# A change to a kernel

A Trainium2 kernel in Tile for eight cores. Each change is traced through the code before it is run; then its result is given, and at the end why.

## The inputs

From the reference program:

~~~python
kernel_name = 'mk_adaln_d1_jaxref_r4_3e8f2e'
~~~

The reference program's inputs, by name, type and shape, before any split over the cores:

~~~text
L0_attn_x: bfloat16 [4, 512, 512]
L0_attn_Wxproj: bfloat16 [257, 512]
L0_attn_Winproj: bfloat16 [128, 512]
L0_attn_Woutproj: bfloat16 [512, 128]
L0_attn_conv_w: bfloat16 [512, 1, 4]
L0_attn_conv_b: bfloat16 [512]
L0_attn_A_log: bfloat16 [128]
L0_attn_D: bfloat16 [512]
L0_ffn_w_router: bfloat16 [2, 512]
L0_ffn_w_fc: bfloat16 [2, 2048, 512]
L0_ffn_w_proj: bfloat16 [2, 512, 2048]
L0_c: bfloat16 [4, 512]
L0_wmod: bfloat16 [512, 3072]
~~~

## The kernel

This version passes the check below. Parts that the changes do not touch are left out, as marked.

~~~python
import numpy as np
import concourse.bass as bass
import concourse.tile as tile
from concourse import mybir
from concourse.kernels.custom_comms.mesh import tile_mesh_alltoall_device
from concourse.libnrt import PhysicalAddress, get_dma_mask_from_physical
F32 = mybir.dt.float32
BF16 = mybir.dt.bfloat16
F16 = mybir.dt.float16
I32 = mybir.dt.int32
AF = mybir.ActivationFunctionType
ALU = mybir.AluOpType
ET = mybir.EngineType
L, D, S, H = 512, 512, 128, 2048
T = 256
DT = D // 128
HT = H // 128
BLK = 32
NS = 256 + BLK
NC = 384
XB = 128 - BLK
EPS = 1e-5
HM_SCALE = 1.0 / 64
PIECES = ((0, 2, 0, 256), (0, 1, 256, 512), (1, 2, 256, 512))
def input_shard_spec():
    b = ("core_a", "core_b")
    return {"L0_attn_x": (b, None, None), "L0_wmod": (None, b + ("hbm",))}
def kernel(tc, ins, outs):
# ... lines 29 to 35 left out
    V, A, G, P, SP = nc.vector, nc.scalar, nc.gpsimd, nc.tensor, nc.sync
# ... lines 37 to 40 left out
    ):
        def psum(shape, dt=F32, name="ps"):
            return ps.tile(shape, dt, tag="bank", name=name)
        def st(shape, dt, name):
            return sb.tile(shape, dt, name=name)
        res = [st([128, j1 - j0, hi - lo], BF16, f"res{i}") for i, (j0, j1, lo, hi) in enumerate(PIECES)]
        every = [st([128, 8, j1 - j0, hi - lo], BF16, f"every{i}") for i, (j0, j1, lo, hi) in enumerate(PIECES)]
        with tc.manual_schedule(), nc.allow_non_contiguous_dma(reason="tiny vectors"):
# ... lines 49 to 66 left out
            ROWS = ((0, 0, 4, Wx[2 * S].rearrange("(k p) -> k p", p=128)),
# ... lines 68 to 74 left out
            def row_load(i):
                t, lo, hi, src = ROWS[i]
                SP.dma_start(out=rows[t][lo:hi, :], in_=src)
            def to_vecs(t):
                n = rows[t].shape[0]
                pt = psum([128, 12], BF16, "pvec")
                P.transpose(pt[:, 0:n], rows[t][:], idb[0:n, 0:n])
                return lambda: V.tensor_copy(vecs[t][:], pt[:, 0:n])
            row_load(0)
            row_load(1)
            wfn = st([128, 4, D], BF16, "wfn")
            SP.dma_start(out=wfn[:], in_=w_fc[0, 0:512, :].rearrange("(n p) d -> p n d", p=128))
            tb = np.zeros((8, 128, 9), np.float32)
            for r in range(8):
# ... lines 89 to 95 left out
            for i in range(2, 5):
                row_load(i)
            wfT = st([128, 2, DT, H], BF16, "wfT")
            wpT = [st([128, 2, HT, 256], BF16, f"wpT{c}") for c in range(2)]
            wxT = st([128, DT, 2 * S], BF16, "wxT")
            winT = st([128, DT, S], BF16, "winT")
            def wf_load(e, lo, hi):
                SP.dma_start_transpose(out=wfT[:, e, :, lo:hi], in_=w_fc[e, lo:hi, :])
            def wpc(e, ht, lo, hi):
                return wpT[lo // 256][:, e, ht, lo % 256:(hi - 1) % 256 + 1]
            def wp_load(e, lo, hi):
                SP.dma_start_transpose(out=wpT[lo // 256][:, e, :, lo % 256:(hi - 1) % 256 + 1], in_=w_pj[e, lo:hi, :])
            silu_e = st([16, 128], F32, "silu_e")
            A.activation(silu_e[:], ct[:], AF.Exp, scale=-1.0)
            A.activation(silu_e[:], silu_e[:], AF.Ln, bias=1.0)
            A.activation(silu_e[:], silu_e[:], AF.Exp, scale=-1.0)
            warm = st([128, 512], BF16, "warm")
            V.memset(warm[:], 0.25)
            iota = st([128, 2, NC], F16, "iota")
            for j in range(2):
                for c0, c1, n, s0 in ((0, 128, 1, 0), (128, 256, 1, 128 + BLK), (256, NC, 128 // BLK, 128)):
                    G.iota(iota[:, j, c0:c1], pattern=[[0, n], [1, (c1 - c0) // n]], base=s0 - 128 * j,
                           channel_multiplier=-1, allow_small_or_imprecise_dtypes=True)
            tok = st([128, 2], F32, "tok")
            G.iota(tok[:], pattern=[[128, 2]], base=0, channel_multiplier=1, allow_small_or_imprecise_dtypes=True)
            nst = st([128, 2], F32, "nst")
            G.iota(nst[:], pattern=[[-128, 2]], base=NS, channel_multiplier=-1, allow_small_or_imprecise_dtypes=True)
            ones_h = st([128, 128], F16, "ones_h")
            G.memset(ones_h[:], 1.0)
            eps_t = st([128, 1], F32, "eps_t")
            G.memset(eps_t[:], EPS)
            ones_f = st([128, 128], F32, "ones_f")
            G.memset(ones_f[:], 1.0)
            mones = st([128, 128], F16, "mones")
            G.memset(mones[:], -1.0)
            zero = st([128, T], F32, "zero")
            G.memset(zero[:], 0.0)
            R = st([128, DT, 4], F16, "R")
            G.memset(R[:, :, 2], 1.0)
            G.memset(R[:, :, 3], 0.0)
            id16 = st([128, 128], F16, "id16")
            V.tensor_scalar(id16[:], iota[:, 0, 0:128], 0.0, None, ALU.is_equal)
            idb = st([128, 128], BF16, "idb")
            V.tensor_copy(idb[:], id16[:])
            po = [psum([128, D], F32, f"po{j}") for j in range(2)]
            small = psum([128, 16], F32, "small")
            def warmup(n, pt=po[1]):
                for i in range(n):
                    P.matmul(pt[:], warm[:, 0:128], warm[:], start=True, stop=True, skip_group_check=True)
            warmup(7)
            sc = st([128, 4, DT], F16, "sc")
            scr = st([16, 128], F16, "scr")
            msend = st([128, 8, 3], F32, "msend")
            mod = st([128, 8, 3], F32, "mod")
            modc = mod[:].rearrange("p r m -> p (r m)")
            sa_, ca_, ga_, sb_, cb_, gb_ = [modc[:, 4 * i:4 * i + 4] for i in range(6)]
            dk = [st([128, 4, 128], F16, f"dk{d}") for d in range(DT)]
            def taps(d, eng=V, ks=range(4)):
                for k in ks:
                    eng.tensor_scalar(dk[d][:, k, :], id16[:], cwf[:, d, k:k + 1], None, ALU.mult)
            cwf = st([128, DT, 4], F32, "cwf")
            A.copy(cwf[:], cw[:])
            def taps_a(d, ks):
                for k in ks:
                    A.activation(dk[d][:, k, :], id16[:], AF.Copy, scale=cwf[:, d, k:k + 1])
            taps_a(0, range(4))
            taps_a(2, (0, 1))
            tri = st([128, 2, 128], F16, "tri")
            trc = st([128, 128], F16, "trc")
            V.tensor_scalar(trc[:], iota[:, 0, 0:128], 0.0, -1.0, ALU.is_ge, ALU.mult)
            def tri_j(j):
                V.tensor_scalar(tri[:, j, :], id16[:], nst[:, j:j + 1], None, ALU.mult)
                V.tensor_add(tri[:, j, :], tri[:, j, :], trc[:])
            tri_j(0)
            V.tensor_mul(scr[:], silu_e[:], ct[:])
            pt16 = psum([128, 16], F16, "tpc")
            P.transpose(pt16[:], scr[:], id16[0:16, 0:16])
            tri_j(1)
            st6 = st([128, 3, 6], F32, "st6")
            mvq = st([3, 2], F32, "mvq")
            V.bn_stats(st6[0:3, 2, :], xq[:])
            V.tensor_copy(sc[:].rearrange("p b k -> p (b k)"), pt16[:])
            V.bn_aggr(mvq[:], st6[0:3, 2, :])
            warmup(1)
            pm = psum([128, 3, 4], F32, "pm")
            for m in range(3):
                for k in range(DT):
                    P.matmul(pm[:, m, :], wsh[:, k, m * 128:(m + 1) * 128], sc[:, :, k], start=k == 0, stop=k == DT - 1)
            xT = st([128, DT, T], BF16, "xT")
            ptx = psum([128, DT, T], BF16, "ptx")
            for d in range(DT):
                for j in range(2):
                    P.transpose(ptx[:, d, j * 128:(j + 1) * 128], xo[:, j, d * 128:(d + 1) * 128], idb[:])
            pwin = psum([128, DT, S], BF16, "pwin")
            for d in range(DT):
                P.transpose(pwin[:, d, :], winn[:, d * 128:(d + 1) * 128], idb[:])
            vec0 = to_vecs(0)
            warmup(6)
            for h in range(2):
                V.tensor_copy(msend[:, h::2, :], pm[:].rearrange("p m b -> p b m"))
            tile_mesh_alltoall_device(tc, mod[:], msend[:], replica_groups=[list(range(8))])
            SP.dma_start_transpose(out=wxT[:], in_=Wx[0:2 * S, :])
            wf_load(0, 512, 1280)
            wpn = st([128, H], BF16, "wpn")
            SP.dma_start(out=wpn[:], in_=w_pj[0, 0:128, :])
            n16 = st([128, 2, D], F16, "n16")
            nq = st([3, D], F16, "nq")
            mv1 = st([128, 2, 2], F32, "mv1")
            rs1 = st([128, 2], F32, "rs1")
            rsq = st([3, 1], F32, "rsq")
            V.bn_stats(st6[:, 0, :], xo[:, 0, :])
            V.bn_aggr(mv1[:, 0, :], st6[:, 0, :])
            vec0()
            V.bn_stats(st6[:, 1, :], xo[:, 1, :])
            V.bn_aggr(mv1[:, 1, :], st6[:, 1, :])
            def rstd(o, var, n=128):
                A.activation(o, var, AF.Ln, bias=eps_t[0:n, :])
                A.activation(o, o, AF.Exp, scale=-0.5)
            rstd(rsq[:], mvq[:, 1:2], 3)
            rstd(rs1[:, 0:1], mv1[:, 0, 1:2])
            A.copy(winT[:], pwin[:])
            rstd(rs1[:, 1:2], mv1[:, 1, 1:2])
            taps_a(2, (2, 3))
            V.tensor_scalar(n16[:, 0, :], xo[:, 0, :], mv1[:, 0, 0:1], rs1[:, 0:1], ALU.subtract, ALU.mult)
            V.tensor_scalar(nq[:], xq[:], mvq[:, 0:1], rsq[:], ALU.subtract, ALU.mult)
            ca1 = st([128, 4], F32, "ca1")
            V.tensor_scalar(ca1[:], ca_, 1.0, None, ALU.add)
            V.tensor_scalar(n16[:, 1, :], xo[:, 1, :], mv1[:, 1, 0:1], rs1[:, 1:2], ALU.subtract, ALU.mult)
            taps(3, G, (0, 1))
            wdr = st([128, DT, 128], BF16, "wdr")
            G.tensor_copy(wdr[:], wd.unsqueeze(2).to_broadcast([128, DT, 128]))
            taps(3, G, (2, 3))
            ptt = [psum([128, 2, T], F16, f"tp{i}") for i in range(2)]
            for j in range(2):
                for d in range(DT):
                    P.transpose(ptt[d % 2][:, d // 2, j * 128:(j + 1) * 128], n16[:, j, d * 128:(d + 1) * 128], id16[:])
            ptq = psum([128, DT, 4], F16, "tpq")
            for d in range(DT):
                P.transpose(ptq[:, d, 0:3], nq[:, d * 128:(d + 1) * 128], id16[0:3, 0:3])
            caf = st([128, 4], F32, "caf")
            V.tensor_scalar(caf[:], ca_, 1.0, flag, ALU.add, ALU.mult)
            saf = st([128, 4], F32, "saf")
            V.tensor_scalar(saf[:], sa_, flag, None, ALU.mult)
            hTa = st([128, DT, T + 4], F16, "hT")
            for d in range(DT):
                o, i = hTa[:, d, 3:3 + T], ptt[d % 2][:, d // 2, :]
                if d % 2 == 0:
                    V.tensor_scalar(o, i, ca1[:, d:d + 1], sa_[:, d:d + 1], ALU.mult, ALU.add)
                else:
                    A.activation(o, i, AF.Identity, scale=ca1[:, d:d + 1], bias=sa_[:, d:d + 1])
            hq = st([128, DT, 3], F32, "hq")
            V.tensor_mul(hq[:], ptq[:, :, 0:3], caf[:].unsqueeze(2).to_broadcast([128, DT, 3]))
            V.tensor_add(hTa[:, :, 0:3], hq[:], saf[:].unsqueeze(2).to_broadcast([128, DT, 3]))
            wdc = st([128, DT], F32, "wdc")
            G.tensor_sub(wdc[:], wrc[:, 1, :], wrc[:, 0, :])
            sb1 = st([128, 8], F32, "sb1")
            G.tensor_copy(sb1[:, 0:4], sb_)
            G.tensor_scalar(sb1[:, 4:8], cb_, 1.0, None, ALU.add)
            wrj = st([128, 2, DT], F32, "wrj")
            G.tensor_mul(wrj[:, 0, :], sb1[:, 4:8], wdc[:])
            G.tensor_mul(wrj[:, 1, :], sb1[:, 0:4], wdc[:])
            taps(1, G, (0, 1))
            sp_ = st([128, 2], F32, "sp_")
            V.tensor_reduce(sp_[:], wrj[:], mybir.AxisListType.X, ALU.add)
            gsrc = modc.rearrange("p (x y) -> p x y", y=12)[:, :, 8:12]
            g2 = st([128, 2, 4], F32, "g2")
            gab = st([128, 2, 4], F32, "gab")
            gtmp = st([128, 2, 4], F32, "gtmp")
            V.tensor_scalar(g2[:], gsrc, 2.0, None, ALU.mult)
            V.tensor_scalar(gab[:], gsrc, 0.0, 0.5, ALU.is_ge, ALU.subtract)
            V.scalar_tensor_tensor(gtmp[:], g2[:], -1.0, g2[:], ALU.mult, ALU.max)
            V.scalar_tensor_tensor(gab[:], gtmp[:], 0.5, gab[:], ALU.max, ALU.mult)
            ga, gcl = gab[:, 0, :], gab[:, 1, :]
            to_vecs(1)()
            taps(1, V, (2, 3))
            gas = st([128, DT], F32, "gas")
            G.tensor_scalar(gas[:], ga, 1.0 / HM_SCALE, None, ALU.mult)
            dg = st([128, DT], F32, "dg")
            G.tensor_mul(dg[:], ga, dv)
            wog = st([128, DT, S], F16, "wog")
            def wog_d(eng, d):
                eng.tensor_scalar(wog[:, d, :], wo[:, d, :], gas[:, d:d + 1], None, ALU.mult)
            wog_d(G, 0)
            wog_d(G, 1)
            xc = [st([128, T], F16, f"xc{d}") for d in range(DT)]
            pd = psum([128, T], F32, "pd")
            for d in range(DT):
                P.matmul(pd[:], wdr[:, d, :], hTa[:, d, 3:T + 3], start=d == 0, stop=d == DT - 1)
            pS = small[:, 0:2]
            P.matmul(pS, ones_f[:], sp_[:], start=True, stop=True, skip_group_check=True)
            u = st([128, T], F32, "u")
            A.activation(u[:], pd[:], AF.Abs)
            A.activation(u[:], u[:], AF.Exp, scale=-1.0)
            A.activation(u[:], u[:], AF.Ln, bias=1.0)
            a_neg = st([128, 1], F32, "a_neg")
            A.activation(a_neg[:], al, AF.Exp)
            def conv(d):
                pt = psum([128, T], F32, "conv")
                for k in range(4):
                    P.matmul(pt[:], dk[d][:, k, :], hTa[:, d, k:k + T], start=k == 0, stop=k == 3)
                if d == 3:
                    A.activation(xc[d][:], pt[:], AF.Identity, bias=cbf[:, d:d + 1])
                else:
                    V.tensor_scalar(xc[d][:], pt[:], cbf[:, d:d + 1], None, ALU.add)
            def proj(pt, w, i):
                for d in (0, 2, 3, 1):
                    P.matmul(pt[:], w[:, d, :], i(d), start=d == 0, stop=d == 1)
            own = lambda d: hTa[:, d, 3:T + 3]
            delta = st([128, T], F32, "delta")
            dA = st([128, T], F32, "dA")
            conv(0)
            S01 = st([128, 2], F32, "S01")
            V.tensor_copy(S01[:], pS)
            S0m = st([128, 1], F32, "S0m")
            V.tensor_scalar(S0m[:], S01[:, 0:1], -1.0 / D, None, ALU.mult)
            conv(2)
            wrp = st([128, DT], F32, "wrp")
            G.tensor_scalar(wrp[:], wrj[:, 0, :], S0m[:], None, ALU.add)
            G.tensor_copy(R[:, :, 0], wrp[:])
            G.tensor_sub(R[:, :, 1], wrp[:], R[:, :, 0])
            RD32 = st([128, DT, 2], F32, "RD32")
            RD = st([128, DT, 4], F16, "RD")
            G.tensor_mul(RD32[:, :, 0], wrp[:], dg[:])
            G.tensor_copy(RD32[:, :, 1], dg[:])
            G.tensor_copy(RD[:, :, 0::2], RD32[:])
            G.tensor_sub(RD[:, :, 1::2], RD32[:], RD[:, :, 0::2])
            gb_rep = st([128, DT, 128], F16, "gb_rep")
            G.tensor_copy(gb_rep[:], gcl.unsqueeze(2).to_broadcast([128, DT, 128]))
            V.scalar_tensor_tensor(delta[:], pd[:], 0.0, u[:], ALU.max, ALU.add)
            conv(3)
            conv(1)
            V.tensor_scalar(a_neg[:], a_neg[:], -1.0, None, ALU.mult)
            wog_d(V, 2)
            wog_d(V, 3)
            A.activation(dA[:], delta[:], AF.Exp, scale=a_neg[:])
            A.copy(xT[:], ptx[:])
            bup = st([128, T], F32, "bup")
            bu = st([128, T], F32, "bu")
            hs = st([128, T], F32, "hs")
            pB = psum([128, T], F32, "pB")
            proj(pB, wxT[:, :, 0:S], own)
            V.tensor_mul(bup[:], delta[:], pB[:])
            px = psum([128, T], F32, "px")
            proj(px, winT[:], lambda d: xc[d][:])
            V.tensor_mul(bu[:], px[:], bup[:])
            V.tensor_tensor_scan(hs[:], dA[:], bu[:], 0.0, ALU.mult, ALU.add)
            hsend = st([128, 8, 1], F32, "hsend")
            hrecv = st([128, 8, 1], F32, "hrecv")
            V.tensor_scalar(hsend[:, :, 0], who[:, 0, 0:8], hs[:, T - 1:T], None, ALU.mult)
            tile_mesh_alltoall_device(tc, hrecv[:], hsend[:], replica_groups=[list(range(8))])
            wf_load(0, 1280, 2048)
            wf_load(1, 0, 1024)
            wf_load(1, 1024, 2048)
            for p in ((0, 128, 256), (1, 0, 256), (0, 256, 512), (1, 256, 384), (1, 384, 512)):
                wp_load(*p)
            pC = psum([128, T], F32, "pC")
            proj(pC, wxT[:, :, S:2 * S], own)
            cum = st([128, T], F32, "cum")
            V.tensor_tensor_scan(cum[:], dA[:], zero[:], 1.0, ALU.mult, ALU.add)
            dD = st([128, DT, 128], F16, "dD")
            for d in range(DT):
                V.tensor_scalar(dD[:, d, :], id16[:], dg[:, d:d + 1], None, ALU.mult)
            cs = st([128, T], F32, "cs")
            A.activation(cs[:], pC[:], AF.Copy, scale=HM_SCALE)
            hml = st([128, T], F32, "hml")
            cm = st([128, T], F32, "cm")
            G.tensor_mul(hml[:], cs[:], hs[:])
# ... lines 363 to 365 left out
            G.tensor_mul(S0n[:, 0:1], S01[:, 1:2], S0n[:, 2:3])
            G.tensor_scalar(S0n[:, 1:2], S0n[:, 0:1], EPS, None, ALU.mult)
            G.tensor_scalar(S0n[:, 0:1], S0n[:, 0:1], -1.0, None, ALU.mult)
            pv = small[:, 4:8]
            for d in range(DT):
                P.matmul(pv, wog[:, d, :], R[:, d, :], start=d == 0, stop=d == DT - 1, skip_group_check=True)
            v0 = st([128, 4], F32, "v0")
            A.copy(v0[:], pv)
            v32 = st([128, 2], F32, "v32")
            V.tensor_add(v32[:], v0[:, 0::2], v0[:, 1::2])
            vv = st([128, 4], F16, "vv")
            V.tensor_copy(vv[:, 0::2], v32[:])
            V.tensor_sub(vv[:, 1::2], v32[:], vv[:, 0::2])
            qm = small[:, 8:12].rearrange("p (j q) -> p j q", j=2)
            def q_add(j, lhsT, rhs, start=False, stop=False):
                for k in range(2):
                    P.matmul(qm[:, j, :], lhsT, rhs[:, k::2], start=start and k == 0, stop=stop and k == 1, skip_group_check=True)
            for j in range(2):
                for d in range(DT):
                    q_add(j, xT[:, d, j * 128:(j + 1) * 128], R[:, d, :], start=d + j == 0)
                for d in range(DT):
                    q_add(j, xc[d][:, j * 128:(j + 1) * 128], RD[:, d, :])
            gbr = st([128, D], F32, "gbr")
            prow = psum([128, 512], F32, "row_gb")
            for d in range(DT):
                P.matmul(prow[:, d * 128:(d + 1) * 128], gb_rep[:, d, :], id16[:], start=True, stop=True, skip_group_check=True)
            A.copy(gbr[:], prow[:])
            for j in range(2):
                P.matmul(po[j][:], idb[:], xo[:, j, :], start=True, stop=False, skip_group_check=True)
            pw = psum([128, D], F16, "tpw")
            for d in range(DT):
                P.transpose(pw[:, d * 128:(d + 1) * 128], wog[:, d, :], id16[:])
            woT = st([128, D], F16, "woT")
            A.copy(woT[:], pw[:])
            def wf_group(d):
                pt = psum([128, 512], BF16, "tpwf")
                for n in range(4):
                    P.transpose(pt[:, n * 128:(n + 1) * 128], wfn[:, n, d * 128:(d + 1) * 128], idb[:])
                return lambda: A.copy(wfT[:, 0, d, 0:512], pt[:])
            wf0 = wf_group(0)
            wf1 = wf_group(1)
            wf0()
            wf1()
            def wp_group(i):
                pt = psum([128, 8, 128], BF16, "tpwp")
                for n in range(8):
                    P.transpose(pt[:, n, :], wpn[:, (i * 8 + n) * 128:(i * 8 + n + 1) * 128], idb[:])
                return lambda: A.copy(wpT[0][:, 0, i * 8:i * 8 + 8, 0:128], pt[:])
            wf2 = wf_group(2)
            wf2()
            wp_group(0)()
            for j in range(2):
                for d in range(DT):
                    P.matmul(po[j][:, d * 128:(d + 1) * 128], xc[d][:, j * 128:(j + 1) * 128], dD[:, d, :],
                             start=False, stop=False, skip_group_check=True)
            h0 = st([128, 1], F32, "h0")
            V.tensor_reduce(h0[:], hrecv[:, :, 0], mybir.AxisListType.X, ALU.add)
            hm = st([128, T], F16, "hm")
            for j in range(2):
                V.scalar_tensor_tensor(hm[:, j * 128:(j + 1) * 128], cm[:, j * 128:(j + 1) * 128], h0[:],
                                       hml[:, j * 128:(j + 1) * 128], ALU.mult, ALU.add)
            for j in range(2):
                q_add(j, hm[:, j * 128:(j + 1) * 128], vv, stop=True)
            for j in range(2):
                P.matmul(po[j][:], hm[:, j * 128:(j + 1) * 128], woT[:], start=False, stop=True, skip_group_check=True)
            wf3 = wf_group(3)
            wpb = wp_group(1)
            junk = st([128, D], F32, "junk")
            ssq = st([128, 1], F32, "ssq")
            vr = st([128, 3], F32, "vr")
            st2 = st([128, 6], F32, "st2")
            sm = st([128, 2], F32, "sm")
            mm = st([128, 1], F32, "mm")
            za = st([128, 2], F32, "za")
            zz = st([128, 2], F32, "zz")
            n2 = st([128, 2, D], BF16, "n2")
            zq = st([128, 2], F32, "zq")
            zc = qm[:, :, 0]
            V.tensor_scalar(sm[:], qm[:, :, 1], -1.0 / D, None, ALU.mult)
            V.tensor_copy(zq[:], zc)
            V.scalar_tensor_tensor(za[:], zc, -1.0, zq[:], ALU.mult, ALU.max)
            V.bn_stats(st2[:], po[0][:])
            A.activation(junk[:], po[1][:], AF.Square, accum_out=ssq[:])
            A.activation(n2[:, 0, :], po[0][:], AF.Identity, bias=sm[:, 0:1])
            V.tensor_mul(mm[:], sm[:, 1:2], sm[:, 1:2])
            V.tensor_mul(zz[:], za[:], zc)
            V.bn_aggr(vr[:, 0:2], st2[:])
            V.tensor_scalar(zz[:], zz[:], S0n[:, 1:2], None, ALU.add)
            V.scalar_tensor_tensor(vr[:, 2:3], ssq[:], 1.0 / D, mm[:], ALU.mult, ALU.subtract)
            e1 = st([128, 2], F16, "e1")
            V.scalar_tensor_tensor(e1[:], vr[:, 1:3], S0n[:, 0:1], zz[:], ALU.mult, ALU.is_lt)
            rsb = st([128, 2], BF16, "rsb")
            rsf = st([128, 2], F32, "rsf")
            rs2 = st([128, 2], F32, "rs2")
            A.activation(rs2[:], vr[:, 1:3], AF.Ln, bias=eps_t[:])
            A.activation(rsb[:], rs2[:], AF.Exp, scale=-0.5)
            A.activation(rs2[:], rs2[:], AF.Exp, scale=-0.5)
            V.tensor_scalar(n2[:, 1, :], po[1][:], sm[:, 1:2], None, ALU.add)
            V.tensor_copy(rsf[:], rsb[:])
            pr = small[:, 12:15]
            P.matmul(pr[:, 0:1], tri[:, 0, :], e1[:, 0:1], start=True, stop=True, skip_group_check=True)
            P.matmul(pr[:, 1:2], mones[:], e1[:, 0:1], start=True, stop=False, skip_group_check=True)
            P.matmul(pr[:, 1:2], tri[:, 1, :], e1[:, 1:2], start=False, stop=True, skip_group_check=True)
            P.matmul(pr[:, 2:3], ones_h[:], e1[:, 0:1], start=True, stop=False, skip_group_check=True)
            P.matmul(pr[:, 2:3], ones_h[:], e1[:, 1:2], start=False, stop=True, skip_group_check=True)
            pos = pr
            wf3()
            perm = st([128, 2, NC], BF16, "perm")
            for j in range(2):
                V.tensor_scalar(perm[:, j, :], iota[:, j, :], pos[:, j:j + 1], rsf[:, j:j + 1], ALU.is_equal, ALU.mult)
            eo_i = st([128, 1], I32, "eo_i")
            h2T = st([128, DT, NS], BF16, "h2T")
            permT = st([128, 3, T], BF16, "permT")
            ptg = [[psum([128, 2, w], F32, f"gat{w}{i}") for i in range(2)] for w in (128, 160)]
            for j in range(2):
                for b, (lo, hi) in enumerate(((0, 128), (128, NS))):
                    for d in range(DT):
                        P.matmul(ptg[b][d // 2][:, d % 2, :], n2[:, j, d * 128:(d + 1) * 128], perm[:, j, lo:hi],
                                 start=j == 0 and d % 2 == 0, stop=j == 1, skip_group_check=True)
            for b, (lo, hi) in enumerate(((0, 128), (128, NS))):
                for d in range(DT):
                    o, i = h2T[:, d, lo:hi], ptg[b][d // 2][:, d % 2, :]
                    if d >= 2:
                        V.tensor_scalar(o, i, sb1[:, 4 + d:5 + d], sb1[:, d:d + 1], ALU.mult, ALU.add)
                    else:
                        A.activation(o, i, AF.Identity, scale=sb1[:, 4 + d:5 + d], bias=sb1[:, d:d + 1])
            ptp3 = psum([128, 3, T], BF16, "tpp")
            for j in range(2):
                for b, c0 in enumerate((0, 128, 256)):
                    P.transpose(ptp3[:, b, j * 128:(j + 1) * 128], perm[:, j, c0:c0 + 128], idb[:])
            A.copy(permT[:], ptp3[:])
            wpb()
            V.tensor_scalar(eo_i[:], pos[:, 2:3], 128.5, None, ALU.is_gt)
            posc = st([128, 2], F32, "posc")
            V.tensor_copy(posc[:], pos[:, 0:2])
            nd = st([128, 1], F32, "nd")
            V.tensor_scalar(nd[:], pos[:, 2:3], 128.0, None, ALU.subtract)
            V.tensor_mul(nd[:], nd[:], nd[:])
            ext_i = st([128, 1], I32, "ext_i")
            V.tensor_scalar(ext_i[:], nd[:], BLK * BLK + 0.5, None, ALU.is_gt)
            z = st([128, 2], F32, "z")
            V.tensor_mul(z[:], zq[:], rs2[:])
            x1 = st([128, 2, D], F32, "x1")
            A.copy(x1[:, 0, :], po[0][:])
            V.tensor_copy(x1[:, 1, :], po[1][:])
            pw_ = st([128, 2], F32, "pw_")
            A.activation(pw_[:], z[:], AF.Abs, bias=S01[:, 1:2])
            A.activation(pw_[:], pw_[:], AF.Exp, scale=-1.0)
            V.tensor_scalar_add(pw_[:], pw_[:], 1.0)
            V.tensor_mul(pw_[:], pw_[:], rsf[:])
            V.reciprocal(pw_[:], pw_[:])
            COL = ((0, 128), (128, 128), (256, BLK))
            aT = [st([128, HT, w], BF16, f"aT{b}") for b, (_, w) in enumerate(COL)]
            def fc(pt, e, h, w, hts):
                for i, ht in enumerate(hts):
                    for d in range(DT):
                        P.matmul(pt[:, i * w:(i + 1) * w], wfT[:, e, d, ht * 128:(ht + 1) * 128], h(d),
                                 start=d == 0, stop=d == DT - 1)
            pend = []
            def act_end():
                if pend:
                    V.tensor_mul(*pend.pop())
            def act(pt, out):
                n = pt.shape[0]
                hb = wk.tile([128, 512], BF16, name="hb")[0:n, :]
                mx = wk.tile([128, 512], BF16, name="mx")[0:n, :]
                A.copy(hb, pt)
                V.tensor_scalar(mx, hb, 0.25, None, ALU.mult)
                act_end()
                V.tensor_max(mx, mx, hb)
                pend.append((out, mx, hb))
            def chosen(fn):
                with tc.If(eo > 0) as cmp:
                    fn(1)
                with cmp.Else():
                    fn(0)
            def flat(a):
                return a.rearrange("p h t -> p (h t)")
            hcol = lambda b: (lambda d: h2T[:, d, COL[b][0]:COL[b][0] + COL[b][1]])
            for e in range(2):
                for h4 in range(HT // 4):
# ... lines 547 to 550 left out
            pts = psum([128, 512], F32, "fc")
            chosen(lambda e: fc(pts, e, hcol(2), BLK, range(HT)))
            act(pts[:], flat(aT[2][:]))
            act_end()
            CS = ((0, 256), (256, 384), (384, 512))
            ys = [[st([128, hi - lo], BF16, f"ys{c}{e}") for e in range(2)] for c, (lo, hi) in enumerate(CS)]
            yo = st([128, D], BF16, "yo")
            def proj_e(c, e, mid=None):
                lo, hi = CS[c]
                pt = psum([128, hi - lo], F32, "pj")
                for ht in range(HT):
                    if mid and ht == HT // 2:
                        mid()
                    P.matmul(pt[:], aT[e][:, ht, :], wpc(e, ht, lo, hi), start=ht == 0, stop=ht == HT - 1)
                V.tensor_mul(ys[c][e][:], pt[:], gbr[:, lo:hi])
            def part_o(pt, e, lo, hi):
                for ht in range(HT):
                    q = ht % 4 * BLK
                    P.matmul(pt[q:q + BLK, :], aT[2][:, ht, :], wpc(e, ht, lo, hi), start=ht < 4, stop=ht >= HT - 4,
                             tile_position=(0, q), skip_group_check=True)
            def proj_o(lo, hi):
                pt = psum([128, 256], F32, "pj")
                chosen(lambda e: part_o(pt, e, lo, hi))
                V.tensor_mul(yo[:, lo:hi], pt[:], gbr[:, lo:hi])
            def fin(pts, c, blks, first, last):
                lo, hi = CS[c]
                for j in range(2):
                    for blk in blks:
                        y = yo[:, lo:hi] if blk == 2 else ys[c][blk][:]
                        P.matmul(pts[j][:], permT[:, blk, j * 128:(j + 1) * 128], y, start=blk == first, stop=blk == last)
            def fin_out(pts, c):
                lo, hi = CS[c]
                for j in range(2):
                    r = res[0][:, j, :] if c == 0 else res[1 + j][:, 0, lo - 256:hi - 256]
                    V.scalar_tensor_tensor(r, pts[j][:], pw_[:, j:j + 1], x1[:, j, lo:hi], ALU.mult, ALU.add)
# ... lines 586 to 593 left out
            def of_e(a):
                return a.rearrange("p o n -> p (o n)")
            def corr_x(lo, hi, pt):
                py = pt[0:XB, 0:hi - lo]
                for ht in range(HT):
                    P.matmul(py, aX[:, ht, :], of_e(wpT[lo // 256][:, bass.ds(eo, 1), ht, :]), start=ht == 0,
                             stop=ht == HT - 1)
                V.tensor_mul(yX[:, lo:hi], py, gbr[0:XB, lo:hi])
            def add_x(lo, hi, pts):
                for j in range(2):
                    pt = pts[j][:, 0:hi - lo]
                    P.matmul(pt, pTX[:, j * 128:(j + 1) * 128], yX[:, lo:hi], start=True, stop=True)
                    V.scalar_tensor_tensor(x1[:, j, lo:hi], pt, pb[:, j:j + 1], x1[:, j, lo:hi], ALU.mult, ALU.add)
# ... lines 607 to 664 left out
            def fin1():
                fin(f1, 1, (0, 1, 2), 0, 2)
                fin(f2, 2, (0, 2), 0, 1)
                fin_out(f1, 1)
# ... lines 669 to 690 left out
def _core(arm, r):
    from concourse.libnrt import logical_to_physical_core_id
    lg = arm.logical - arm.logical % 8 + r
    return PhysicalAddress.from_phys(logical_to_physical_core_id(lg), node_id=arm.pa.node_id)
def _mask(arm, src, dst):
    return get_dma_mask_from_physical(_core(arm, src).phys, _core(arm, dst).phys)
~~~

## The check

Each version is built for the chip and then run in the instruction-level simulator with its race detector on. The run must end, and the outputs must be finite and agree with the reference within bounds. A version can fail by a data race, a semaphore race, a deadlock, NaN or inf, wrong values, a read of memory that it has not written, or a refusal by the build. The simulator fills memory that was never written with NaN and refuses most reads of bytes that still belong to an earlier tile. Tile gives a tile its slot at its first write; tiles of one tag take their slots in the order in which the code first writes them, while other ready work may be reordered; a deadlock over slots is found when the kernel is built.

## Change 1, to the kernel above

~~~diff
--- before.py
+++ after.py
@@ -138,11 +138,11 @@
             idb = st([128, 128], BF16, "idb")
             V.tensor_copy(idb[:], id16[:])
             po = [psum([128, D], F32, f"po{j}") for j in range(2)]
-            small = psum([128, 16], F32, "small")
-            def warmup(n, pt=po[1]):
+            small = psum([128, 32], F32, "small")
+            warm_b = psum([128, 512], F32, "warm_b")
+            def warmup(n):
                 for i in range(n):
-                    P.matmul(pt[:], warm[:, 0:128], warm[:], start=True, stop=True, skip_group_check=True)
-            warmup(7)
+                    P.matmul(warm_b[:], warm[:, 0:128], warm[:], start=True, stop=True, skip_group_check=True)
             sc = st([128, 4, DT], F16, "sc")
             scr = st([16, 128], F16, "scr")
             msend = st([128, 8, 3], F32, "msend")
@@ -176,7 +176,6 @@
             V.bn_stats(st6[0:3, 2, :], xq[:])
             V.tensor_copy(sc[:].rearrange("p b k -> p (b k)"), pt16[:])
             V.bn_aggr(mvq[:], st6[0:3, 2, :])
-            warmup(1)
             pm = psum([128, 3, 4], F32, "pm")
             for m in range(3):
                 for k in range(DT):
@@ -190,7 +189,10 @@
             for d in range(DT):
                 P.transpose(pwin[:, d, :], winn[:, d * 128:(d + 1) * 128], idb[:])
             vec0 = to_vecs(0)
-            warmup(6)
+            for j in range(2):
+                P.matmul(po[j][:], idb[:], xo[:, j, :], start=True, stop=False, skip_group_check=True)
+            warmup(1)
+            V.bn_stats(st6[:, 0, :], xo[:, 0, :])
             for h in range(2):
                 V.tensor_copy(msend[:, h::2, :], pm[:].rearrange("p m b -> p b m"))
             tile_mesh_alltoall_device(tc, mod[:], msend[:], replica_groups=[list(range(8))])
@@ -203,7 +205,6 @@
             mv1 = st([128, 2, 2], F32, "mv1")
             rs1 = st([128, 2], F32, "rs1")
             rsq = st([3, 1], F32, "rsq")
-            V.bn_stats(st6[:, 0, :], xo[:, 0, :])
             V.bn_aggr(mv1[:, 0, :], st6[:, 0, :])
             vec0()
             V.bn_stats(st6[:, 1, :], xo[:, 1, :])
@@ -211,11 +212,12 @@
             def rstd(o, var, n=128):
                 A.activation(o, var, AF.Ln, bias=eps_t[0:n, :])
                 A.activation(o, o, AF.Exp, scale=-0.5)
+            rstd(rs1[:, 0:1], mv1[:, 0, 1:2])
             rstd(rsq[:], mvq[:, 1:2], 3)
-            rstd(rs1[:, 0:1], mv1[:, 0, 1:2])
+            rstd(rs1[:, 1:2], mv1[:, 1, 1:2])
             A.copy(winT[:], pwin[:])
-            rstd(rs1[:, 1:2], mv1[:, 1, 1:2])
             taps_a(2, (2, 3))
+            taps_a(3, (3,))
             V.tensor_scalar(n16[:, 0, :], xo[:, 0, :], mv1[:, 0, 0:1], rs1[:, 0:1], ALU.subtract, ALU.mult)
             V.tensor_scalar(nq[:], xq[:], mvq[:, 0:1], rsq[:], ALU.subtract, ALU.mult)
             ca1 = st([128, 4], F32, "ca1")
@@ -224,7 +226,7 @@
             taps(3, G, (0, 1))
             wdr = st([128, DT, 128], BF16, "wdr")
             G.tensor_copy(wdr[:], wd.unsqueeze(2).to_broadcast([128, DT, 128]))
-            taps(3, G, (2, 3))
+            taps(3, G, (2,))
             ptt = [psum([128, 2, T], F16, f"tp{i}") for i in range(2)]
             for j in range(2):
                 for d in range(DT):
@@ -243,6 +245,7 @@
                     V.tensor_scalar(o, i, ca1[:, d:d + 1], sa_[:, d:d + 1], ALU.mult, ALU.add)
                 else:
                     A.activation(o, i, AF.Identity, scale=ca1[:, d:d + 1], bias=sa_[:, d:d + 1])
+            taps_a(1, (0,))
             hq = st([128, DT, 3], F32, "hq")
             V.tensor_mul(hq[:], ptq[:, :, 0:3], caf[:].unsqueeze(2).to_broadcast([128, DT, 3]))
             V.tensor_add(hTa[:, :, 0:3], hq[:], saf[:].unsqueeze(2).to_broadcast([128, DT, 3]))
@@ -254,7 +257,7 @@
             wrj = st([128, 2, DT], F32, "wrj")
             G.tensor_mul(wrj[:, 0, :], sb1[:, 4:8], wdc[:])
             G.tensor_mul(wrj[:, 1, :], sb1[:, 0:4], wdc[:])
-            taps(1, G, (0, 1))
+            taps(1, G, (1,))
             sp_ = st([128, 2], F32, "sp_")
             V.tensor_reduce(sp_[:], wrj[:], mybir.AxisListType.X, ALU.add)
             gsrc = modc.rearrange("p (x y) -> p x y", y=12)[:, :, 8:12]
@@ -319,9 +322,6 @@
             G.tensor_copy(RD32[:, :, 1], dg[:])
             G.tensor_copy(RD[:, :, 0::2], RD32[:])
             G.tensor_sub(RD[:, :, 1::2], RD32[:], RD[:, :, 0::2])
-            gb_rep = st([128, DT, 128], F16, "gb_rep")
-            G.tensor_copy(gb_rep[:], gcl.unsqueeze(2).to_broadcast([128, DT, 128]))
-            V.scalar_tensor_tensor(delta[:], pd[:], 0.0, u[:], ALU.max, ALU.add)
             conv(3)
             conv(1)
             V.tensor_scalar(a_neg[:], a_neg[:], -1.0, None, ALU.mult)
@@ -329,6 +329,9 @@
             wog_d(V, 3)
             A.activation(dA[:], delta[:], AF.Exp, scale=a_neg[:])
             A.copy(xT[:], ptx[:])
+            dD = st([128, DT, 128], F16, "dD")
+            for d in range(2):
+                G.tensor_scalar(dD[:, d, :], id16[:], dg[:, d:d + 1], None, ALU.mult)
             bup = st([128, T], F32, "bup")
             bu = st([128, T], F32, "bu")
             hs = st([128, T], F32, "hs")
@@ -348,12 +351,14 @@
             wf_load(1, 1024, 2048)
             for p in ((0, 128, 256), (1, 0, 256), (0, 256, 512), (1, 256, 384), (1, 384, 512)):
                 wp_load(*p)
+            gb_rep = st([128, DT, 128], F16, "gb_rep")
+            G.tensor_copy(gb_rep[:], gcl.unsqueeze(2).to_broadcast([128, DT, 128]))
+            V.scalar_tensor_tensor(delta[:], pd[:], 0.0, u[:], ALU.max, ALU.add)
             pC = psum([128, T], F32, "pC")
             proj(pC, wxT[:, :, S:2 * S], own)
             cum = st([128, T], F32, "cum")
             V.tensor_tensor_scan(cum[:], dA[:], zero[:], 1.0, ALU.mult, ALU.add)
-            dD = st([128, DT, 128], F16, "dD")
-            for d in range(DT):
+            for d in range(2, DT):
                 V.tensor_scalar(dD[:, d, :], id16[:], dg[:, d:d + 1], None, ALU.mult)
             cs = st([128, T], F32, "cs")
             A.activation(cs[:], pC[:], AF.Copy, scale=HM_SCALE)
@@ -376,48 +381,44 @@
             vv = st([128, 4], F16, "vv")
             V.tensor_copy(vv[:, 0::2], v32[:])
             V.tensor_sub(vv[:, 1::2], v32[:], vv[:, 0::2])
-            qm = small[:, 8:12].rearrange("p (j q) -> p j q", j=2)
-            def q_add(j, lhsT, rhs, start=False, stop=False):
-                for k in range(2):
-                    P.matmul(qm[:, j, :], lhsT, rhs[:, k::2], start=start and k == 0, stop=stop and k == 1, skip_group_check=True)
-            for j in range(2):
-                for d in range(DT):
-                    q_add(j, xT[:, d, j * 128:(j + 1) * 128], R[:, d, :], start=d + j == 0)
-                for d in range(DT):
-                    q_add(j, xc[d][:, j * 128:(j + 1) * 128], RD[:, d, :])
-            gbr = st([128, D], F32, "gbr")
-            prow = psum([128, 512], F32, "row_gb")
-            for d in range(DT):
-                P.matmul(prow[:, d * 128:(d + 1) * 128], gb_rep[:, d, :], id16[:], start=True, stop=True, skip_group_check=True)
-            A.copy(gbr[:], prow[:])
-            for j in range(2):
-                P.matmul(po[j][:], idb[:], xo[:, j, :], start=True, stop=False, skip_group_check=True)
+            def wf_group(d):
+                pt = psum([128, 512], BF16, "tpwf")
+                for n in range(4):
+                    P.transpose(pt[:, n * 128:(n + 1) * 128], wfn[:, n, d * 128:(d + 1) * 128], idb[:])
+                return lambda: A.copy(wfT[:, 0, d, 0:512], pt[:])
+            def wp_group(i):
+                pt = psum([128, 8, 128], BF16, "tpwp")
+                for n in range(8):
+                    P.transpose(pt[:, n, :], wpn[:, (i * 8 + n) * 128:(i * 8 + n + 1) * 128], idb[:])
+                return lambda: A.copy(wpT[0][:, 0, i * 8:i * 8 + 8, 0:128], pt[:])
             pw = psum([128, D], F16, "tpw")
             for d in range(DT):
                 P.transpose(pw[:, d * 128:(d + 1) * 128], wog[:, d, :], id16[:])
             woT = st([128, D], F16, "woT")
             A.copy(woT[:], pw[:])
-            def wf_group(d):
-                pt = psum([128, 512], BF16, "tpwf")
-                for n in range(4):
-                    P.transpose(pt[:, n * 128:(n + 1) * 128], wfn[:, n, d * 128:(d + 1) * 128], idb[:])
-                return lambda: A.copy(wfT[:, 0, d, 0:512], pt[:])
-            wf0 = wf_group(0)
-            wf1 = wf_group(1)
-            wf0()
-            wf1()
-            def wp_group(i):
-                pt = psum([128, 8, 128], BF16, "tpwp")
-                for n in range(8):
-                    P.transpose(pt[:, n, :], wpn[:, (i * 8 + n) * 128:(i * 8 + n + 1) * 128], idb[:])
-                return lambda: A.copy(wpT[0][:, 0, i * 8:i * 8 + 8, 0:128], pt[:])
-            wf2 = wf_group(2)
-            wf2()
-            wp_group(0)()
+            wf_group(0)()
+            wf_group(1)()
+            qa = small[:, 8:16].rearrange("p (j q) -> p j q", j=2)
+            qm = small[:, 16:20].rearrange("p (j q) -> p j q", j=2)
+            for j in range(2):
+                for d in range(DT):
+                    P.matmul(qa[:, j, :], xT[:, d, j * 128:(j + 1) * 128], R[:, d, :], start=d + j == 0, stop=False,
+                             skip_group_check=True)
+                for d in range(DT):
+                    P.matmul(qa[:, j, :], xc[d][:, j * 128:(j + 1) * 128], RD[:, d, :], start=False, stop=d == DT - 1,
+                             skip_group_check=True)
+            qc = st([128, 2, 4], F32, "qc")
+            q0 = st([128, 2, 2], F32, "q0")
+            qs = st([128, 2, 2], F32, "qs")
+            wf_group(2)()
             for j in range(2):
                 for d in range(DT):
                     P.matmul(po[j][:, d * 128:(d + 1) * 128], xc[d][:, j * 128:(j + 1) * 128], dD[:, d, :],
                              start=False, stop=False, skip_group_check=True)
+            wf_group(3)()
+            wpa = wp_group(0)
+            V.tensor_copy(qc[:], qa)
+            V.tensor_add(q0[:], qc[:, :, 0::2], qc[:, :, 1::2])
             h0 = st([128, 1], F32, "h0")
             V.tensor_reduce(h0[:], hrecv[:, :, 0], mybir.AxisListType.X, ALU.add)
             hm = st([128, T], F16, "hm")
@@ -425,11 +426,11 @@
                 V.scalar_tensor_tensor(hm[:, j * 128:(j + 1) * 128], cm[:, j * 128:(j + 1) * 128], h0[:],
                                        hml[:, j * 128:(j + 1) * 128], ALU.mult, ALU.add)
             for j in range(2):
-                q_add(j, hm[:, j * 128:(j + 1) * 128], vv, stop=True)
+                for k in range(2):
+                    P.matmul(qm[:, j, :], hm[:, j * 128:(j + 1) * 128], vv[:, k::2], start=j + k == 0, stop=k == 1,
+                             skip_group_check=True)
             for j in range(2):
                 P.matmul(po[j][:], hm[:, j * 128:(j + 1) * 128], woT[:], start=False, stop=True, skip_group_check=True)
-            wf3 = wf_group(3)
-            wpb = wp_group(1)
             junk = st([128, D], F32, "junk")
             ssq = st([128, 1], F32, "ssq")
             vr = st([128, 3], F32, "vr")
@@ -439,16 +440,15 @@
             za = st([128, 2], F32, "za")
             zz = st([128, 2], F32, "zz")
             n2 = st([128, 2, D], BF16, "n2")
-            zq = st([128, 2], F32, "zq")
-            zc = qm[:, :, 0]
-            V.tensor_scalar(sm[:], qm[:, :, 1], -1.0 / D, None, ALU.mult)
-            V.tensor_copy(zq[:], zc)
-            V.scalar_tensor_tensor(za[:], zc, -1.0, zq[:], ALU.mult, ALU.max)
+            zq = qs[:, :, 0]
+            V.tensor_add(qs[:], qm, q0[:])
+            V.tensor_scalar(sm[:], qs[:, :, 1], -1.0 / D, None, ALU.mult)
+            V.scalar_tensor_tensor(za[:], zq, -1.0, zq, ALU.mult, ALU.max)
             V.bn_stats(st2[:], po[0][:])
             A.activation(junk[:], po[1][:], AF.Square, accum_out=ssq[:])
             A.activation(n2[:, 0, :], po[0][:], AF.Identity, bias=sm[:, 0:1])
             V.tensor_mul(mm[:], sm[:, 1:2], sm[:, 1:2])
-            V.tensor_mul(zz[:], za[:], zc)
+            V.tensor_mul(zz[:], za[:], zq)
             V.bn_aggr(vr[:, 0:2], st2[:])
             V.tensor_scalar(zz[:], zz[:], S0n[:, 1:2], None, ALU.add)
             V.scalar_tensor_tensor(vr[:, 2:3], ssq[:], 1.0 / D, mm[:], ALU.mult, ALU.subtract)
@@ -462,38 +462,48 @@
             A.activation(rs2[:], rs2[:], AF.Exp, scale=-0.5)
             V.tensor_scalar(n2[:, 1, :], po[1][:], sm[:, 1:2], None, ALU.add)
             V.tensor_copy(rsf[:], rsb[:])
-            pr = small[:, 12:15]
+            pr = small[:, 20:23]
             P.matmul(pr[:, 0:1], tri[:, 0, :], e1[:, 0:1], start=True, stop=True, skip_group_check=True)
             P.matmul(pr[:, 1:2], mones[:], e1[:, 0:1], start=True, stop=False, skip_group_check=True)
             P.matmul(pr[:, 1:2], tri[:, 1, :], e1[:, 1:2], start=False, stop=True, skip_group_check=True)
             P.matmul(pr[:, 2:3], ones_h[:], e1[:, 0:1], start=True, stop=False, skip_group_check=True)
             P.matmul(pr[:, 2:3], ones_h[:], e1[:, 1:2], start=False, stop=True, skip_group_check=True)
+            gbr = st([128, D], F32, "gbr")
+            prow = psum([128, 512], F32, "row_gb")
+            for d in range(DT):
+                P.matmul(prow[:, d * 128:(d + 1) * 128], gb_rep[:, d, :], id16[:], start=True, stop=True, skip_group_check=True)
+            wpb = wp_group(1)
             pos = pr
-            wf3()
+            wpa()
             perm = st([128, 2, NC], BF16, "perm")
             for j in range(2):
                 V.tensor_scalar(perm[:, j, :], iota[:, j, :], pos[:, j:j + 1], rsf[:, j:j + 1], ALU.is_equal, ALU.mult)
             eo_i = st([128, 1], I32, "eo_i")
             h2T = st([128, DT, NS], BF16, "h2T")
             permT = st([128, 3, T], BF16, "permT")
-            ptg = [[psum([128, 2, w], F32, f"gat{w}{i}") for i in range(2)] for w in (128, 160)]
-            for j in range(2):
-                for b, (lo, hi) in enumerate(((0, 128), (128, NS))):
+            gb = [psum([128, 512], F32, f"gat{i}") for i in range(3)]
+            parts = ((0, 128), (128, NS))
+            def gat(d, b):
+                if b == 0:
+                    return gb[d // 2][:, d % 2 * NS:d % 2 * NS + 128]
+                return gb[d // 2][:, 128:NS] if d % 2 == 0 else gb[2][:, d // 2 * 160:d // 2 * 160 + 160]
+            for j in range(2):
+                for b, (lo, hi) in enumerate(parts):
                     for d in range(DT):
-                        P.matmul(ptg[b][d // 2][:, d % 2, :], n2[:, j, d * 128:(d + 1) * 128], perm[:, j, lo:hi],
-                                 start=j == 0 and d % 2 == 0, stop=j == 1, skip_group_check=True)
-            for b, (lo, hi) in enumerate(((0, 128), (128, NS))):
-                for d in range(DT):
-                    o, i = h2T[:, d, lo:hi], ptg[b][d // 2][:, d % 2, :]
-                    if d >= 2:
-                        V.tensor_scalar(o, i, sb1[:, 4 + d:5 + d], sb1[:, d:d + 1], ALU.mult, ALU.add)
-                    else:
-                        A.activation(o, i, AF.Identity, scale=sb1[:, 4 + d:5 + d], bias=sb1[:, d:d + 1])
+                        P.matmul(gat(d, b), n2[:, j, d * 128:(d + 1) * 128], perm[:, j, lo:hi],
+                                 start=j == 0 and (d, b) in ((0, 0), (2, 0), (1, 1)), stop=j == 1, skip_group_check=True)
+            for b, d, eng in ((0, 0, A), (0, 2, V), (0, 1, A), (0, 3, V), (1, 0, A), (1, 2, V), (1, 1, A), (1, 3, A)):
+                lo, hi = parts[b]
+                if eng is V:
+                    V.tensor_scalar(h2T[:, d, lo:hi], gat(d, b), sb1[:, 4 + d:5 + d], sb1[:, d:d + 1], ALU.mult, ALU.add)
+                else:
+                    A.activation(h2T[:, d, lo:hi], gat(d, b), AF.Identity, scale=sb1[:, 4 + d:5 + d], bias=sb1[:, d:d + 1])
             ptp3 = psum([128, 3, T], BF16, "tpp")
             for j in range(2):
                 for b, c0 in enumerate((0, 128, 256)):
                     P.transpose(ptp3[:, b, j * 128:(j + 1) * 128], perm[:, j, c0:c0 + 128], idb[:])
             A.copy(permT[:], ptp3[:])
+            A.copy(gbr[:], prow[:])
             wpb()
             V.tensor_scalar(eo_i[:], pos[:, 2:3], 128.5, None, ALU.is_gt)
             posc = st([128, 2], F32, "posc")
@@ -504,7 +514,7 @@
             ext_i = st([128, 1], I32, "ext_i")
             V.tensor_scalar(ext_i[:], nd[:], BLK * BLK + 0.5, None, ALU.is_gt)
             z = st([128, 2], F32, "z")
-            V.tensor_mul(z[:], zq[:], rs2[:])
+            V.tensor_mul(z[:], zq, rs2[:])
             x1 = st([128, 2, D], F32, "x1")
             A.copy(x1[:, 0, :], po[0][:])
             V.tensor_copy(x1[:, 1, :], po[1][:])
~~~

### Trace

1. The hunks, in order.
   - `small` grows to `[128, 32]`. A new bank tile `warm_b` takes the warmup matmuls, and `warmup(7)` goes.
   - `warmup(1)` before `pm` goes.
   - `warmup(6)` becomes the two `po[j]` opening matmuls plus `warmup(1)`. `V.bn_stats(st6[:, 0, :], ...)` moves up before `msend`.
   - The `rstd` calls are reordered, and `taps_a(3, (3,))` is added.
   - `taps(3, G, (2, 3))` becomes `(2,)`; `taps(1, G, (0, 1))` becomes `(1,)` with `taps_a(1, (0,))` on ScalarE.
   - `gb_rep` and the write of `delta` leave their place between `RD` and `conv(3)`, and reappear after the second alltoall and the weight loads.
   - `dD` is split: d = 0, 1 on GpSimd before `bup`, d = 2, 3 on VectorE later.
   - The `q` sums become `qa` (small 8:16) and `qm` (small 16:20), with `qc`, `q0`, `qs`. The `wf`/`wp` groups and `gbr` are reordered.
   - `pr` moves to small 20:23. `gbr`/`prow` and `wpb` go after it.
   - Four `gat` tiles become three, `gb[0..2]`, with packed columns. `zq` becomes `qs[:, :, 0]`.

2. Warmup and `po`. Does a later start clear the early `po` contents? `warm_b` is its own `bank` tile, so its `start=True` touches another bank. `po[j]` opens with `start=True, stop=False` from `idb` and `xo`. The next matmuls into it are `dD` ones with `start=False` and then `hm`/`woT` with `start=False, stop=True`. The old reopening matmul is removed, and x is added once. This closes.

3. Bank count at the front. The pool size is in left-out lines 37 to 40; PSUM itself has 8 banks. `po[0]` now lives from the front. Around `warmup(1)` the live tiles are `pm`, `ptx`, `pwin`, `pvec`, `po0`, `po1`, `warm_b`: seven, since `pt16` was already copied to `sc`. By `tp0`, `tp1`, `tpq`, the tiles `pm` and `warm_b` have had their last accesses, and `pwin` ends with `A.copy(winT...)`. Later allocations wait on copies traced earlier. No cycle shows.

4. Tap pieces. Is every `dk` tap still written before its conv? `dk[3]`: k = 0, 1 on G, 2 on G, 3 by `taps_a(3, (3,))`. `dk[1]`: 0 by `taps_a(1, (0,))`, 1 on G, 2 and 3 by `taps(1, V, (2, 3))`. All come before `conv(3)` and `conv(1)`, and `cwf` was written earlier by `A.copy`. This closes.

5. `delta`. Who writes it before its first read? `delta = st([128, T], F32, "delta")` makes the tile before `conv(0)`. In the passing code its one printed write, `V.scalar_tensor_tensor(delta[:], pd[:], 0.0, u[:], ALU.max, ALU.add)`, stood before `conv(3)`. After the change the printed order is:
   - `conv(3)`, `conv(1)`, the `a_neg` negation, `wog_d(V, 2)`, `wog_d(V, 3)`;
   - `A.activation(dA[:], delta[:], AF.Exp, scale=a_neg[:])`, which reads all 256 columns of `delta`;
   - `V.tensor_mul(bup[:], delta[:], pB[:])`, a second read;
   - `bu`, the scan into `hs`, `hsend`, the alltoall, then `wf_load` and `wp_load`;
   - only then `V.scalar_tensor_tensor(delta[:], ...)`.
   
   Could a scheduler move the write ahead of the reads? Dependencies are formed from the access order in the code: the read comes first, so the later write becomes a write-after-read that must wait for the reads. The body also sits under `tc.manual_schedule()`. The write is therefore after both reads on every legal order. Could a left-out line write `delta` earlier? The left-out ranges precede its creation (the last of them ends at line 95) or come after its first read (363 to 365 and beyond). The stretch from creation to first read is printed in full and holds no other write. The tile is unique by name, and its slot comes only with the first write. The ScalarE activation thus reads bytes that nothing in this kernel has put there as `delta`.

6. Consequences of step 5. The bytes hold either the NaN fill or data of no defined owner. If the read ran on, `dA` and `bup` would be NaN and go through `bu`, `hs`, `hsend` and `hrecv` to `h0` on the receiving cores. The read itself comes before any of these values. The late write of `delta` has no printed consumer: `cum` reads `dA`, not `delta`.

7. Does the late move create a slot cycle through `pd`? `pd` is now held until the write on VectorE after the `hsend` multiply. Live then: `po0`, `po1`, `small`, `pd`, plus `pB`, `px`; `ptx` ended with `A.copy(xT...)`. `pC` is written next and fits in eight banks. No bank deadlock follows from the printed lines.

8. `gb_rep` and `dD`. `gb_rep` is read only by the `prow` matmuls, now after `pr`, so the later write still precedes them. `dD` d = 0, 1 reads `dg`, written earlier on G, and `id16`. GpSimd touches only SBUF there. Both halves are written before the `po` accumulation. This closes.

9. `qa` and `qm` in `small`. Do starts there destroy open groups? `pv` is finished before `qa` opens at d + j = 0, and the Trainium skill's PSUM page says a start clears written-bits over the whole bank, not data. `qa` j = 1 finds clear bits in its own columns and overwrites, then accumulates. `qm` opens at j + k = 0 after `qa` has ended; the data of `qa` stays for `V.tensor_copy(qc[:], qa)`. `pr` opens after `qm` ends. Values: the old code added columns 0 with 1 and 2 with 3 through `rhs[:, k::2]`; the new `qc[:, :, 0::2]` plus `qc[:, :, 1::2]` gives the same sums. `V.tensor_add(qs[:], qm, q0[:])` has one PSUM input, which that page allows. This closes.

10. Packed `gat`. Columns in `gb[0]`: d = 0, b = 0 at 0:128; d = 0, b = 1 at 128:288; d = 1, b = 0 at 288:416. `gb[1]` is alike for d = 2, 3. `gb[2]`: d = 1 at 0:160, d = 3 at 160:320. All lie within 512 and are disjoint. Starts at (0,0), (2,0), (1,1) with j = 0 are the first matmul issued into each bank; others find clear bits and overwrite. This closes.

11. Banks at the tail. After `wpa()` the live set is `po0`, `po1`, `small`, `prow`, the `wpb` tile and three `gat`, eight. `tpp` is the ninth and waits for a `gat` bank, whose copies precede `A.copy(permT...)` on ScalarE. `prow` and `wpb` are copied after that, and no earlier work waits on them. No cycle shows.

12. Weighing. Steps 2 to 4 and 7 to 11 found no fault. Step 5 is a fault on every schedule: `delta` is consumed by `dA` and `bup` before its only write. The forecast is a refused read of memory that was never written, met at the `dA` activation; NaN further on would be only its consequence, and a build that cannot place the tile before its first write is a less likely way to meet the same fault.

Verdict before the run: it reads memory that it has not written, or goes out of bounds (chance of passing: 2 in 100).

### Result

The version read memory that it had not written, or went out of bounds.

~~~text
concourse.bass_interp.WorkerFailure: Worker process crashed during simulation: 1 (exit code 1), 2 (exit code 1), 3 (exit code 1), 4 (exit code 1), 5 (exit code 1), 6 (exit code 1), 7 (exit code 1), 8 (exit code 1)
Worker 1 raised RuntimeError: Attempt to read data for sbuf tensor delta_366 (id: 85) accessed memory that's uninitialized
(The other workers' errors are in this exception's `raised`, and on stderr.)
~~~

## Trying a fix

Step 5 found this fault. The message's `delta_366` is the SBUF tile `delta`, and worker 1 is one of the eight that fail alike, at the `dA` activation. The repair restores the write before `conv(3)`, ahead of both reads; `gb_rep` stays late.

~~~diff
--- before.py
+++ after.py
@@ -323,4 +323,5 @@
             G.tensor_copy(RD[:, :, 0::2], RD32[:])
             G.tensor_sub(RD[:, :, 1::2], RD32[:], RD[:, :, 0::2])
+            V.scalar_tensor_tensor(delta[:], pd[:], 0.0, u[:], ALU.max, ALU.add)
             conv(3)
             conv(1)
@@ -354,5 +355,4 @@
             gb_rep = st([128, DT, 128], F16, "gb_rep")
             G.tensor_copy(gb_rep[:], gcl.unsqueeze(2).to_broadcast([128, DT, 128]))
-            V.scalar_tensor_tensor(delta[:], pd[:], 0.0, u[:], ALU.max, ALU.add)
             pC = psum([128, T], F32, "pC")
             proj(pC, wxT[:, :, S:2 * S], own)
~~~

`pd` and `u` are complete before `conv(0)`, so the restored write has its inputs and precedes the `dA` and `bup` reads. It frees the bank of `pd` early, as in the passing kernel, and adds no tile. The remaining risk is a fault that the early stop hid: the split `qa`/`qm` sums or the packed `gat` columns. A recount of these finds none, so a pass is likely. Chance of passing: 90 in 100.

The patched version passed the check.

The run confirms that the build places the tiles and that the outputs agree in the simulator; the patched version was not run on a chip. The patch cures the fault and gives up only the late place of the `delta` write; by the printed order, a place just before the `dA` activation should also do (not run). Two readings go too far: "fail alike" and "at the `dA` activation". The message gives the error text of worker 1 alone and names no instruction.

## Why change 1 failed

Tile builds its dependencies from the accesses in code order, so a write that the code places after a read waits for that read and cannot feed it. The change put the printed write of `delta` after both its readers, the `dA` activation and the `bup` multiply, and the message names `delta` as uninitialized. Before the change the write stood ahead of `conv(3)`, and so ahead of both readers.

A chip would be harmed too (not run): ScalarE and VectorE would compute `dA` and `bup` from whatever bytes lay there, and these feed `hs` and the exchanged state.

The trace in hindsight. The forecast was right, and step 5 decided it, because the stretch from the creation of `delta` to its first read is printed whole and leaves no room for a hidden write.

Step 3's count of seven holds: `small` is created earlier but first written by `pS`.

Steps 3, 7 and 11 rested on the left-out pool size. The patched version keeps every other edit of the change, `warm_b`, the early `po` openings, `small` and `gat` among them, so its pass settles steps 3 and 11 for the simulator. It does not keep the late read of `pd` that step 7 weighs, but the failing version was itself built and reached the simulator, and a slot deadlock is found at the build.

To carry over. When a change moves a block of adjacent lines later, look for every reader of each buffer the block writes; here `gb_rep` could move past the exchange, but the `delta` line beside it could not pass `dA` and `bup`.
